# A change to a kernel

A Trainium2 kernel in Tile for eight cores. Each change is traced through the code before it is run; then its result is given, and at the end why.

## The inputs

From the reference program:

~~~python
kernel_name = 'mk_seq_postln_d2_jaxref_r8_db498f'
~~~

The reference program's inputs, by name, type and shape, before any split over the cores:

~~~text
L0_attn_x: bfloat16 [1, 1024, 256]
L0_attn_Wqkv: bfloat16 [256, 768]
L0_attn_bqkv: bfloat16 [768]
L0_attn_Wo: bfloat16 [256, 256]
L0_attn_bo: bfloat16 [256]
L0_ffn_w_gate: bfloat16 [256, 1024]
L0_ffn_w_up: bfloat16 [256, 1024]
L0_ffn_w_down: bfloat16 [1024, 256]
L1_attn_in_proj_w: bfloat16 [1024, 256]
L1_attn_conv_w: bfloat16 [512, 4]
L1_attn_conv_b: bfloat16 [512]
L1_attn_x_proj_w: bfloat16 [48, 512]
L1_attn_dt_proj_w: bfloat16 [512, 16]
L1_attn_dt_proj_b: bfloat16 [512]
L1_attn_A_log: bfloat16 [512, 16]
L1_attn_D: bfloat16 [512]
L1_attn_out_proj_w: bfloat16 [256, 512]
L1_ffn_gate_w: bfloat16 [16, 256]
L1_ffn_w_gate_up: bfloat16 [16, 256, 352]
L1_ffn_w_down: bfloat16 [16, 176, 256]
L1_ffn_shared_gate_up: bfloat16 [256, 704]
L1_ffn_shared_down: bfloat16 [352, 256]
~~~

## The kernel

This version passes the check below. Parts that the changes do not touch are left out, as marked.

~~~python
import numpy as np
import concourse.bass as bass
from concourse import mybir
AF = mybir.ActivationFunctionType
ALU = mybir.AluOpType
BF = mybir.dt.bfloat16
F16 = mybir.dt.float16
F32 = mybir.dt.float32
I32 = mybir.dt.int32
GROUPS = [list(range(8))]
EPS = 1e-5
MASK = -1e30
STEPS = [[0], [1], [2], [3], [4, 5], [6, 7]]
def input_shard_spec():
    return {"L1_attn_A_log": (("core_a", "core_b", "hbm"), None)}
def _tables():
    import ml_dtypes
    bf = ml_dtypes.bfloat16
    p = np.arange(128)
    mk = np.zeros((8, 128, 128), np.float32)
    for r in range(8):
        k = np.maximum(0, -((-(p - r)) // 8))
# ... lines 23 to 37 left out
            sel[64 + 8 * g + j, g, j, :] = 1.0
    selbc = np.zeros((128, 8, 16), np.float32)
    for base in (0, 32):
        for n in range(16):
            selbc[base + n, :, n] = 1.0
    sely = np.zeros((128, 4, 32), np.float32)
    for j in range(8):
        for n in range(16):
            for g in range(4):
                sely[16 * j + n, g, 8 * g + j] = 1.0
    hs = np.zeros((128, 8), np.float32)
    hs[np.arange(128), np.arange(128) // 16] = 1.0
    big = np.concatenate(
        [ident, mr.reshape(128, 32), hs, sel.reshape(128, 1024), selbc.reshape(128, 128), mx], axis=1
    )
    return mk.astype(bf), big.astype(bf), np.concatenate([ident, sely.reshape(128, 128)], 1).astype(np.float32)
def hi_view(ap2d):
    return ap2d.bitcast(BF).rearrange("p (n two) -> p n two", two=2)[:, :, 1]
def kernel(tc, ins, outs):
    nc = tc.nc
    V, S, G, T = nc.vector, nc.scalar, nc.gpsimd, nc.tensor
    out = outs[0]
    mk_np, big_np, idf_np = _tables()
    mk_d = nc.inline_tensor(mk_np, name="tab_mk")
    big_d = nc.inline_tensor(big_np, name="tab_big")
    idf_d = nc.inline_tensor(idf_np, name="tab_idf")
    pid = nc.sync.partition_id()
    with tc.sbuf_pool(name="w", bufs=1) as wp, tc.sbuf_pool(name="rot", bufs=3) as rp, tc.psum_pool(
        name="ps", bufs=5
    ) as pp:
        def ps(shape=(128, 512), dt=F32):
            return pp.tile(list(shape), dt, name="ps", tag="ps")
        def pacc(shape=(128, 4, 128), dt=F32):
            return pp.tile(list(shape), dt, name="pacc", tag="pacc", bufs=3)
        def sb(shape, dt, name):
            return wp.tile(list(shape), dt, name=name)
        order = tc.manual_schedule(engines={mybir.EngineType.PE})
        order.__enter__()
        acm = tc.sbuf_pool(name="attn", bufs=1)
        ap_ = acm.__enter__()
        def sa(shape, dt, name):
            return ap_.tile(list(shape), dt, name=name)
        ones = sb([128, 512], BF, "ones")
        V.memset(ones[:], 1.0)
        dma = nc.sync.dma_start
        x = ins["L0_attn_x"][0]
        xall = sa([128, 8, 256], BF, "xall")
        big = sb([128, 128 + 40 + 1024 + 128 + 240], BF, "big")
        wqkv = sa([128, 2, 768], BF, "wqkv")
        adma = nc.scalar.dma_start
        xown = sb([128, 256], BF, "xown")
        bkc = sb([128, 2], BF, "bkc")
        brow = sb([1, 768], BF, "brow")
        mk = sb([128, 128], BF, "mk")
        wqkv_d = ins["L0_attn_Wqkv"].rearrange("(k p) n -> p k n", p=128)
        for h in range(2):
            dma(out=xall[:, 2 * h : 2 * h + 2, :], in_=x[256 * h : 256 * h + 256].rearrange("(k p) c -> p k c", p=128))
        adma(out=big[:, 0:168], in_=big_d[:, 0:168])
        adma(out=wqkv[:, :, 0:256], in_=wqkv_d[:, :, 0:256])
        adma(out=wqkv[:, :, 256:512], in_=wqkv_d[:, :, 256:512])
        adma(out=brow[:], in_=ins["L0_attn_bqkv"].rearrange("(o n) -> o n", o=1))
        dma(out=xown[:], in_=x.rearrange("(i r) c -> r i c", r=8)[bass.ds(pid, 1)].rearrange("o i c -> (o i) c"))
        dma(out=xall[:, 4:8, :], in_=x[512:1024].rearrange("(k p) c -> p k c", p=128))
        dma(out=bkc[:], in_=ins["L0_attn_bqkv"][256:512].rearrange("(k p) -> p k", p=128))
        dma(out=mk[:], in_=mk_d[bass.ds(pid, 1)].rearrange("o p s -> (o p) s"))
        dma(out=wqkv[:, :, 512:768], in_=wqkv_d[:, :, 512:768])
        wg = sb([128, 2, 1024], BF, "wg")
        dma(out=wg[:], in_=ins["L0_ffn_w_gate"].rearrange("(k p) n -> p k n", p=128))
        wo = sa([128, 4, 256], BF, "wo")
        V.memset(wo[:], 0.0)
        bvq = sa([128, 4], BF, "bvq")
        V.memset(bvq[:], 0.0)
        bv_d = ins["L0_attn_bqkv"][512:768].rearrange("(c g e h) -> c e h g", c=2, g=4, e=2)
        for q in range(4):
            dma(out=bvq[32 * q : 32 * q + 16, :], in_=bv_d[q // 2, q % 2])
        wo_d = ins["L0_attn_Wo"].rearrange("(c g e h) m -> c e h g m", c=2, g=4, e=2)
        for c in range(2):
            for e in range(2):
                q = 2 * c + e
                for hl in range(2):
                    dma(out=wo[32 * q + 16 * hl : 32 * q + 16 * hl + 16, :, :], in_=wo_d[c, e])
        borow = sb([1, 256], BF, "borow")
        dma(out=borow[:], in_=ins["L0_attn_bo"].rearrange("(o n) -> o n", o=1))
        idf = sb([128, 256], F32, "idf")
        dma(out=idf[:], in_=idf_d[:, :])
        wu = sb([128, 2, 1024], BF, "wu")
        dma(out=wu[:], in_=ins["L0_ffn_w_up"].rearrange("(k p) n -> p k n", p=128))
        wd = sb([128, 2, 4, 256], BF, "wd")
        dma(out=wd[:], in_=ins["L0_ffn_w_down"].rearrange("(f p j) m -> p f j m", f=2, j=4))
        dma(out=big[:, 168:1560], in_=big_d[:, 168:1560])
        win = sb([128, 8, 256], BF, "win")
        for zz in range(2):
            for c in range(4):
                src = ins["L1_attn_in_proj_w"][512 * zz : 512 * zz + 512].rearrange(
                    "(s c a) k -> c s a k", c=4, a=16
                )
                dma(out=win[:, 4 * zz + c, :], in_=src[c])
        wout = sb([128, 2, 512], BF, "wout")
        dma(out=wout[:], in_=ins["L1_attn_out_proj_w"].rearrange("(k p) d -> p k d", p=128))
        xpw = sb([48, 512], BF, "xpw")
        dma(out=xpw[:], in_=ins["L1_attn_x_proj_w"][:, :])
        sgu = sb([128, 2, 704], BF, "sgu")
        dma(out=sgu[:], in_=ins["L1_ffn_shared_gate_up"].rearrange("(k p) n -> p k n", p=128))
        egu = sb([128, 2, 16, 352], BF, "egu")
        def load_egu(k):
            dma(out=egu[:, k], in_=ins["L1_ffn_w_gate_up"].rearrange("e (k p) n -> k p e n", p=128)[k])
        dtw = sb([128, 4, 16], BF, "dtw")
        for c in range(4):
            dma(out=dtw[:, c, :], in_=ins["L1_attn_dt_proj_w"].rearrange("(s c a) r -> c s a r", c=4, a=16)[c])
        load_egu(0)
        dtT = sb([81, 4, 128], BF, "dtT")
        for c in range(4):
            dma(
                out=dtT[80:81, c, :].rearrange("o (s a) -> o s a", a=16),
                in_=ins["L1_attn_dt_proj_b"].rearrange("(o s c a) -> c o s a", o=1, c=4, a=16)[c],
            )
        cwb = sb([128, 4, 4], BF, "cwb")
        cbb = sb([128, 2, 4], BF, "cbb")
        for c in range(4):
            dma(out=cwb[:, c, :], in_=ins["L1_attn_conv_w"].rearrange("(s c a) k -> c s a k", c=4, a=16)[c])
        load_egu(1)
        for c in range(4):
            dma(
                out=cbb[:, 0, c : c + 1],
                in_=ins["L1_attn_conv_b"].rearrange("(s c a o) -> c s a o", c=4, a=16, o=1)[c],
            )
            dma(out=cbb[:, 1, c : c + 1], in_=ins["L1_attn_D"].rearrange("(s c a o) -> c s a o", c=4, a=16, o=1)[c])
        alog = sb([128, 8], BF, "alog")
        dma(out=alog[:], in_=ins["L1_attn_A_log"].rearrange("(g j) n -> (j n) g", g=8))
        edn = sb([128, 22, 256], BF, "edn")
        dma(out=edn[:], in_=ins["L1_ffn_w_down"].rearrange("e i m -> (e i) m").rearrange("(k p) m -> p k m", p=128))
        gw = sb([16, 256], BF, "gw")
        dma(out=gw[:], in_=ins["L1_ffn_gate_w"][:, :])
        sdn = sb([128, 3, 256], BF, "sdn")
        dma(out=sdn[:, 0:2, :], in_=ins["L1_ffn_shared_down"][0:256].rearrange("(k p) n -> p k n", p=128))
        dma(out=sdn[0:96, 2, :], in_=ins["L1_ffn_shared_down"][256:352])
        ident = big[:, 0:128]
        mr = big[:, 128:160]
        hsel = big[:, 160:168]
        sel = big[:, 168:1192].rearrange("p (g m) -> p g m", g=8)
        selbc = big[:, 1192:1320]
        mxt = big[:, 1320:1560]
        identf = idf[:, 0:128]
        sely = idf[:, 128:256].rearrange("p (g m) -> p g m", g=4)
        ident16 = sb([128, 128], F16, "ident16")
        V.tensor_copy(ident16[:], ident)
        zeros = sb([1, 512], BF, "zeros")
        V.memset(zeros[:], 0.0)
        zq = sb([128, 32], BF, "zq")
        V.memset(zq[:], 0.0)
        warmact = sb([1, 1], F32, "warmact")
        mhalf = sb([128, 1], F32, "mhalf")
        G.memset(mhalf[:], -0.5)
        def layernorm(y, name):
            st = rp.tile([128, 6], F32, name=name + "st", tag="lnst")
            mv = rp.tile([128, 2], F32, name=name + "mv", tag="lnmv")
            ve = rp.tile([128, 1], F32, name=name + "ve", tag="lnve")
            rs = rp.tile([128, 1], F32, name=name + "rs", tag="lnrs")
            V.bn_stats(st[:], y)
            V.bn_aggr(mv[:], st[:])
            V.tensor_scalar(ve[:], mv[:, 1:2], EPS, None, ALU.add)
            G.tensor_tensor(rs[:], ve[:], mhalf[:], ALU.pow)
            return mv, rs
        def transpose_split(xn, dst_hi, dst_lo, pst):
            for k in range(2):
                T.transpose(pst[:, k, :], xn[:, 128 * k : 128 * k + 128], identf)
            S.copy(dst_hi, pst[:])
            V.tensor_tensor(dst_lo, pst[:], dst_hi, ALU.subtract)
        PE_ONLY = {mybir.EngineType.PE}
        xT = sa([128, 2, 1024], BF, "xT")
        xoT = sb([128, 2, 128], BF, "xoT")
        bkf = sb([128, 2], F32, "bkf")
        wq = sa([128, 2, 2, 256], BF, "wq")
        brq = sb([1, 2, 256], BF, "brq")
        qh = sa([128, 2, 2, 128], BF, "qh")
        ql = sa([128, 2, 2, 128], BF, "ql")
        kh = sa([128, 2, 1024], BF, "kh")
        kl = sa([128, 2, 1024], BF, "kl")
        vv = sa([128, 8, 16, 32], BF, "vv")
        def warm(n):
            p = ps()
            for _ in range(n):
                T.matmul(p[0:32, :], ones[:, 0:32], ones[:], start=True, stop=True)
        def keep(t_, start=False):
            for q in range(4):
                T.matmul(
                    t_[32 * q : 32 * q + 32, :], zq[:], ones[:], start=start, stop=True, skip_group_check=True
                )
        def xtrans(h):
            pt = (ps if h else pacc)((128, 2, 4, 128), BF)
            for b in range(4):
                for k in range(2):
                    T.transpose(pt[:, k, b, :], xall[:, 4 * h + b, 128 * k : 128 * k + 128], ident)
            for k in range(2):
                (V.tensor_copy if k + h == 0 else S.copy)(
                    xT[:, k, 512 * h : 512 * h + 512], pt[:, k].rearrange("p b s -> p (b s)")
                )
        def qtrans():
            pt = pacc((128, 2, 128), BF)
            for k in range(2):
                T.transpose(pt[:, k, :], xown[:, 128 * k : 128 * k + 128], ident)
            V.tensor_copy(xoT[:], pt[:])
        def qproj():
            pq = pacc((128, 2, 2, 128))
            for c in range(2):
                for e in range(2):
                    for k in range(2):
                        T.matmul(
                            pq[:, c, e, :], wq[:, k, e, 128 * c : 128 * c + 128], xoT[:, k, :], start=(k == 0), stop=False
                        )
                    T.matmul(
                        pq[:, c, e, :], brq[:, e, 128 * c : 128 * c + 128], ones[0:1, 0:128], start=False, stop=True
                    )
            S.copy(qh[:], pq[:])
            S.activation(qsq[:], qh[:].rearrange("p c e t -> p (c e t)"), AF.Square)
            V.tensor_tensor(ql[:], pq[:], qh[:], ALU.subtract)
        def kproj(c, h):
            p = ps()
            for k in range(2):
                T.matmul(
                    p[:],
                    wqkv[:, k, 256 + 128 * c : 384 + 128 * c],
                    xT[:, k, 512 * h : 512 * h + 512],
                    start=(k == 0),
                    stop=(k == 1),
                )
            hs = kh[:, c, 512 * h : 512 * h + 512]
            S.activation(hs, p[:], AF.Identity, bias=bkf[:, c : c + 1])
            V.scalar_tensor_tensor(
                kl[:, c, 512 * h : 512 * h + 512], p[:], bkf[:, c : c + 1], hs, ALU.add, ALU.subtract
            )
        def vproj(b2):
            p = ps((128, 2, 256))
            for b in range(2):
                kb = 2 * b2 + b
                for k in range(2):
                    T.matmul(
                        p[:, b, :], xT[:, k, 128 * kb : 128 * kb + 128], wqkv[:, k, 512:768], start=(k == 0), stop=(k == 1)
                    )
            dst = vv[:, 2 * b2 : 2 * b2 + 2]
            pv = p[:].rearrange("p b (h d) -> p b h d", d=16)
            S.copy(dst[:, :, :, 0:16], pv)
            V.tensor_tensor(dst[:, :, :, 16:32], pv, dst[:, :, :, 0:16], ALU.subtract)
        def scores(step, negm=None):
            banks = []
            for pair in ((0, 1), (2, 3)):
                banks += [ps(), ps()]
                off = 0
                for kb in step:
                    tt = 128 - 16 * kb
                    ks = slice(128 * kb, 128 * kb + 128)
                    qs = slice(16 * kb, 128)
                    def dst(g, c):
                        return banks[g][:, off + 2 * c * tt : off + 2 * (c + 1) * tt].rearrange("p (e t) -> p e t", e=2)
                    for c in range(2):
                        for n, (ka, qa) in enumerate(((kh, qh), (kl, qh), (kh, ql))):
                            for g in pair:
                                rows = slice(32 * g, 32 * g + 32)
                                first = n == 0 and off == 0 and c == 0
                                T.matmul(
                                    dst(g, c), ka[rows, c, ks], qa[rows, c, :, qs], start=first, stop=True,
                                    skip_group_check=not first,
                                )
                    for g in pair:
                        rows = slice(32 * g, 32 * g + 32)
                        T.matmul(
                            banks[g][:, off : off + 4 * tt].rearrange("p (q t) -> p q t", q=4)[:, :, 0:16],
                            mk[rows, :],
                            mr[rows, :].rearrange("p (o t) -> p o t", t=16)[:, 0:1, :].broadcast_to([32, 4, 16]),
                            start=False,
                            stop=True,
                            skip_group_check=True,
                        )
                    if negm is not None:
                        for c in range(2):
                            for g in pair:
                                T.matmul(
                                    dst(g, c),
                                    ones[32 * g : 32 * g + 2, 0:128],
                                    negm[32 * g : 32 * g + 2, 2 * c : 2 * c + 2, qs],
                                    start=False,
                                    stop=True,
                                    skip_group_check=True,
                                )
                    off += 4 * tt
            return banks
        def softnum(step, banks, n0, guard=None, between=None):
            pe = ap_.tile([128, 2048], F32, name="pe", tag="pe", bufs=3)
            pb = pe[:].bitcast(BF).rearrange("p (n two) -> p n two", two=2)
            for g in range(4):
                off = 0
                for kb in step:
                    tt = 128 - 16 * kb
                    def cut(t):
                        return t[:, 4 * off : 4 * off + 16 * tt].rearrange("p (q g t) -> p q g t", q=4, g=4)[:, :, g, :]
                    S.activation(
                        cut(pe[:]),
                        banks[g][:, off : off + 4 * tt].rearrange("p (q t) -> p q t", q=4),
                        AF.Exp,
                        scale=okk[:, kb : kb + 1] if guard is None else 1.0,
                    )
                    eng = G if (n0 + g) % 3 == 2 else V
                    eng.tensor_tensor(cut(pb[:, :, 0]), cut(pe[:]), cut(pb[:, :, 1]), ALU.subtract)
                    off += 4 * tt
                if between is not None:
                    between(g)
            return (pb,)
        def cuts(step, pb):
            off = 0
            for kb in step:
                tt = 128 - 16 * kb
                yield kb, pb[:, off : off + 16 * tt].rearrange("p (q g t) two -> p q g t two", q=4, g=4)
                off += 16 * tt
        def weighted(step, pb, po, pl):
            for kb, v in cuts(step, pb):
                for g in range(4):
                    for q in range(4):
                        T.matmul(
                            po[g // 2][32 * q : 32 * q + 32, g % 2, 16 * kb : 128, :],
                            vv[:, kb, 8 * (q // 2) + 2 * g + q % 2, :],
                            v[:, q, g],
                            start=(kb == 0 and g % 2 == 0),
                            stop=True,
                            skip_group_check=True,
                        )
            for kb, v in cuts(step, pb):
                for two in range(2):
                    for q in range(4):
                        T.matmul(
                            pl[32 * q : 32 * q + 32, 16 * kb : 128, :],
                            ones[:, 0:32],
                            v[:, q, :, :, two].rearrange("p g t -> p t g"),
                            start=(kb == 0 and two == 0),
                            stop=True,
                            skip_group_check=True,
                        )
        rec = rp.tile([128, 128, 4], F32, name="rec", tag="big", bufs=18)
        oT = rp.tile([128, 4, 128], F32, name="oT", tag="big", bufs=18)
        osum = rp.tile([128, 4, 128], F32, name="osum", tag="big", bufs=18)
        oTl = sb([128, 512], BF, "oTl")
        def acc_tiles():
            po = [pacc() for _ in range(2)]
            pl = pacc()
            return [
                t_[:].rearrange("p a x -> p (a x)").rearrange("p (g t two) -> p g t two", g=2, two=2) for t_ in po
            ], pl[:].rearrange("p a x -> p (a x)").rearrange("p (t g) -> p t g", g=4)
        def finish_cols(pl, kb):
            ts = slice(16 * kb, 16 * kb + 16)
            V.reciprocal(rec[:, ts], pl[:, ts])
        bkcol = bkc
        G.memset(wq[:], 0.0)
        G.memset(brq[:], 0.0)
        V.tensor_copy(bkf[:], bkcol[:])
        for e in range(2):
            for k in range(2):
                V.tensor_scalar(
                    wq[:, k, e, :].rearrange("p (h e d) -> p h e d", e=2, d=16)[:, :, e, :],
                    wqkv[:, k, 0:256].rearrange("p (h e d) -> p h e d", e=2, d=16)[:, :, e, :],
                    0.25,
                    None,
                    ALU.mult,
                )
            G.tensor_scalar(
                brq[:, e, :].rearrange("p (h e d) -> p h e d", e=2, d=16)[:, :, e, :],
                brow[:, 0:256].rearrange("p (h e d) -> p h e d", e=2, d=16)[:, :, e, :],
                0.25,
                None,
                ALU.mult,
            )
        bvb = sa([128, 4, 128], BF, "bvb")
        G.tensor_copy(bvb[:], bvq[:].rearrange("p (g o) -> p g o", o=1).broadcast_to([128, 4, 128]))
        qsq = sa([128, 512], BF, "qsq")
        ksq = sa([128, 2, 1024], BF, "ksq")
        qmax = sb([128, 1], F32, "qmax")
        kmax = sb([128, 8], F32, "kmax")
        okk = sb([128, 8], F32, "okk")
        okb = sb([128, 8], BF, "okb")
        cnt = sb([1, 8], F32, "cnt")
        csum = sb([1, 1], F32, "csum")
        flag = sb([1, 1], I32, "flag")
        def square_k(eng, k0, k1):
            ks = slice(128 * k0, 128 * k1)
            eng.tensor_tensor(ksq[:, :, ks], kh[:, :, ks], kh[:, :, ks], ALU.mult)
        def bound_q():
            p = ps((128, 2, 128))
            for e in range(2):
                T.matmul(
                    p[:], ones[:, 0:128], qsq[:].rearrange("p (c e t) -> p c e t", c=2, e=2)[:, :, e, :],
                    start=(e == 0), stop=(e == 1),
                )
            V.tensor_reduce(qmax[:], p[:], mybir.AxisListType.XY, ALU.max)
        def norm_k(k0, k1):
            p = ps()
            for kb in range(k0, k1):
                for c in range(2):
                    T.matmul(
                        p[:, 16 * kb + 8 * c : 16 * kb + 8 * c + 8], ksq[:, c, 128 * kb : 128 * kb + 128], hsel,
                        start=(kb == k0 and c == 0), stop=True, skip_group_check=True,
                    )
            V.tensor_reduce(
                kmax[:, k0:k1], p[:, 16 * k0 : 16 * k1].rearrange("p (k h) -> p k h", h=16), mybir.AxisListType.X, ALU.max
            )
        def check_k(k0, k1):
            V.tensor_scalar(okk[:, k0:k1], kmax[:, k0:k1], qmax[:], 5625.0, ALU.mult, ALU.is_le)
        def raise_flag():
            p = ps()
            T.matmul(p[0:1, 0:8], ones[:, 0:1], okb[:], start=True, stop=True)
            S.activation(cnt[:], p[0:1, 0:8], AF.Copy, accum_out=csum[:])
            G.tensor_scalar(flag[:], csum[:], 1023.5, None, ALU.is_lt)
        def late_check():
            norm_k(4, 8)
            check_k(4, 8)
            V.tensor_copy(okb[:], okk[:])
        warm(4)
        xtrans(0)
        warm(2)
        qtrans()
        warm(1)
        kproj(0, 0)
        kproj(1, 0)
        square_k(G, 0, 1)
        square_k(G, 1, 4)
        qproj()
        norm_k(0, 1)
        warm(2)
        bound_q()
        check_k(0, 1)
        def early_check():
            norm_k(1, 4)
            check_k(1, 4)
        x1 = sb([128, 256], F32, "x1")
        x2 = sb([128, 256], F32, "x2")
        def attend(extra=None, negm=None):
            po, pl = acc_tiles()
            extra = extra or {}
            pend = None
            aorder = tc.manual_schedule(engines={mybir.EngineType.Activation, mybir.EngineType.DVE})
            aorder.__enter__()
            for n, step in enumerate(STEPS):
                banks = scores(step, negm)
                def between(g):
                    for f in extra.get((n, g), ()):
                        f()
                    if n == 0 and g in (1, 3):
                        for _ in range(2):
                            keep(pl.rearrange("p t g -> p (t g)"), start=True)
                    if g == 1 and pend is not None:
                        weighted(*pend, po, pl)
                        if n < 5:
                            keep(pl.rearrange("p t g -> p (t g)"))
                    if g == 2 and pend is not None:
                        for kb in pend[0]:
                            finish_cols(pl, kb)
                pend = (step,) + softnum(step, banks, 4 * n, negm, between)
            weighted(*pend, po, pl)
            warm(2)
            py = ps((128, 256))
            T.matmul(py[:], ones[0:1, 0:128], borow[:], start=True, stop=True)
            for k in range(2):
                T.matmul(
                    py[:, 128 * k : 128 * k + 128], xoT[:, k, :], ident, start=False, stop=True, skip_group_check=True
                )
            for g in range(4):
                T.matmul(py[:], bvb[:, g, :], wo[:, g, :], start=False, stop=True, skip_group_check=True)
            oTf = oT[:].rearrange("p g t -> p (g t)")
            for i in range(2):
                S.copy(osum[:, 2 * i : 2 * i + 2], po[i][:, :, :, 0])
            for i in range(2):
                gs = slice(2 * i, 2 * i + 2)
                V.tensor_tensor(osum[:, gs], po[i][:, :, :, 1], osum[:, gs], ALU.add)
            for kb in pend[0]:
                finish_cols(pl, kb)
            for i in range(2):
                gs = slice(2 * i, 2 * i + 2)
                cs = slice(256 * i, 256 * i + 256)
                V.tensor_tensor(oT[:, gs], osum[:, gs], rec[:, :, gs].rearrange("p t g -> p g t"), ALU.mult)
                V.tensor_tensor(oTl[:, cs], oTf[:, cs], hi_view(oTf)[:, cs], ALU.subtract)
            for f in extra.get("end", ()):
                f()
            aorder.__exit__(None, None, None)
            for g in range(4):
                T.matmul(
                    py[:], hi_view(oTf)[:, 128 * g : 128 * g + 128], wo[:, g, :], start=False, stop=True,
                    skip_group_check=True,
                )
            for g in range(4):
                T.matmul(
                    py[:], oTl[:, 128 * g : 128 * g + 128], wo[:, g, :], start=False, stop=True, skip_group_check=True
                )
            warm(5)
            mv, rs = layernorm(py[:], "ln1")
            V.tensor_scalar(x1[:], py[:], mv[:, 0:1], rs[:], ALU.subtract, ALU.mult)
        def row_max():
            mt = ap_.tile([128, 4, 128], BF, name="mt")
            negm = ap_.tile([128, 4, 128], BF, name="negm")
            V.memset(mt[:], 0.0)
            for c in range(2):
                for e in range(2):
                    for g in range(4):
                        rows = slice(32 * g, 32 * g + 32)
                        mm = rp.tile([128, 2], F32, name="mm", tag="mm", bufs=2)
                        for h in range(2):
                            p = ps()
                            ks = slice(512 * h, 512 * h + 512)
                            for n, (ka, qa) in enumerate(((kh, qh), (kl, qh), (kh, ql))):
                                T.matmul(
                                    p[:], qa[rows, c, e, :], ka[rows, c, ks], start=(n == 0), stop=True,
                                    skip_group_check=(n > 0),
                                )
                            for b in range(4):
                                kb = 4 * h + b
                                T.matmul(
                                    p[:, 128 * b : 128 * b + 128],
                                    mxt[rows, 112 - 16 * kb : 240 - 16 * kb],
                                    mk[rows, :],
                                    start=False,
                                    stop=True,
                                    skip_group_check=True,
                                )
                            V.tensor_reduce(mm[:, h : h + 1], p[:], mybir.AxisListType.X, ALU.max)
                        V.tensor_tensor(mm[:, 0:1], mm[:, 0:1], mm[:, 1:2], ALU.max)
                        hi = mt[:, 2 * c + e, 32 * g : 32 * g + 1]
                        V.tensor_scalar(hi, mm[:, 0:1], -1.0, None, ALU.mult)
                        V.scalar_tensor_tensor(
                            mt[:, 2 * c + e, 32 * g + 1 : 32 * g + 2], mm[:, 0:1], -1.0, hi, ALU.mult, ALU.subtract
                        )
            pt = ps((128, 4, 128), BF)
            for i in range(4):
                T.transpose(pt[:, i, :], mt[:, i, :], ident)
            V.tensor_copy(negm[:], pt[:])
            return negm
        porder = tc.manual_schedule(engines={mybir.EngineType.Pool})
        porder.__enter__()
        attend(
            {
                (0, 0): [early_check],
                (0, 1): [lambda: vproj(0)],
                (0, 3): [lambda: xtrans(1)],
                (1, 1): [lambda: kproj(0, 1)],
                (1, 3): [lambda: kproj(1, 1), lambda: square_k(G, 4, 8)],
                (2, 1): [lambda: vproj(1)],
                (3, 0): [late_check],
                (3, 1): [lambda: vproj(2)],
                (4, 1): [lambda: vproj(3)],
                "end": [raise_flag],
            }
        )
        x1T = sb([128, 2, 2, 128], F16, "x1T")
        wgv = wg[:].rearrange("p k (f m j) -> p k f j m", f=2, j=4)
        wuv = wu[:].rearrange("p k (f m j) -> p k f j m", f=2, j=4)
        P4 = ((0, 0), (0, 1), (1, 0), (1, 1))
        def gate_up(f):
            pg = ps((128, 4, 128))
            pu = ps((128, 4, 128))
            for dstt, wv in ((pg, wgv), (pu, wuv)):
                for n, (hl, k) in enumerate(P4):
                    for j in range(4):
                        first = n == 0 and j == 0
                        T.matmul(
                            dstt[:, j, :], wv[:, k, f, j, :], x1T[:, hl, k, :], start=first, stop=True,
                            skip_group_check=not first,
                        )
            return pg, pu
        def sparse_act(f, pg, pu):
            sg = rp.tile([128, 4, 128], F32, name="sg", tag="big", bufs=18)
            h = rp.tile([128, 4, 128], F32, name="h", tag="big", bufs=18)
            kk = rp.tile([128, 4, 128], F32, name="kk", tag="big", bufs=18)
            S.activation(sg[:], pg[:], AF.Silu)
            V.tensor_tensor(h[:], sg[:], pu[:], ALU.mult)
            for j in range(4):
                V.tensor_scalar(
                    kk[:, j, :].bitcast(I32), h[:, j, :].bitcast(I32), 0x7FFFFFFC, 3 - j, ALU.bitwise_and, ALU.bitwise_or
                )
            kp = kk[:].rearrange("p (a b) t -> p a b t", b=2)
            mx = rp.tile([128, 2, 128], F32, name="mx", tag="mx", bufs=2)
            mn = rp.tile([128, 2, 128], F32, name="mn", tag="mn", bufs=2)
            V.tensor_tensor(mx[:], kp[:, :, 0, :], kp[:, :, 1, :], ALU.max)
            V.tensor_tensor(mn[:], kp[:, :, 0, :], kp[:, :, 1, :], ALU.min)
            t1 = rp.tile([128, 128], F32, name="t1", tag="t1", bufs=2)
            t2 = rp.tile([128, 128], F32, name="t2", tag="t2", bufs=2)
            V.tensor_tensor(t1[:], mx[:, 0, :], mx[:, 1, :], ALU.min)
            V.tensor_tensor(t2[:], mn[:, 0, :], mn[:, 1, :], ALU.max)
            V.tensor_tensor(t1[:], t1[:], t2[:], ALU.max)
            msk = rp.tile([128, 4, 128], F32, name="msk", tag="big", bufs=18)
            V.tensor_tensor(
                msk[:], kk[:], t1[:].rearrange("p (o t) -> p o t", o=1).broadcast_to([128, 4, 128]), ALU.is_ge
            )
            hm = rp.tile([128, 4, 128], F32, name="hm", tag="big", bufs=18)
            hl_ = rp.tile([128, 4, 128], BF, name="hl", tag="hl", bufs=2)
            (G if f == 0 else V).tensor_tensor(hm[:], h[:], msk[:], ALU.mult)
            hmf = hm[:].rearrange("p j t -> p (j t)")
            (G if f == 0 else V).tensor_tensor(hl_[:].rearrange("p j t -> p (j t)"), hmf, hi_view(hmf), ALU.subtract)
            return hi_view(hmf), hl_
        winT = sb([128, 2, 8, 128], BF, "winT")
        xpT = sb([128, 4, 80], BF, "xpT")
        xpp = sb([48, 4, 8, 16], BF, "xpp")
        woutT = sb([128, 4, 256], BF, "woutT")
        wop = sb([128, 2, 4, 8, 16], BF, "wop")
        gwT = sb([128, 2, 16], BF, "gwT")
        cw = sb([128, 4, 4], F32, "cw")
        cb = sb([128, 2, 4], F32, "cb")
        nega = sb([128, 8], F32, "nega")
        diag = sb([128, 4, 5, 128], BF, "diag")
        def prep_small():
            G.tensor_copy(cw[:], cwb[:])
            G.tensor_copy(cb[:], cbb[:])
        def prep_diag(eng, c):
            for k in range(4):
                eng.tensor_scalar(diag[:, c, k, :], ident, cw[:, c, k : k + 1], None, ALU.mult)
            eng.tensor_scalar(diag[:, c, 4, :], ident, cb[:, 0, c : c + 1], None, ALU.mult)
        def prep_win(k):
            pt = ps((128, 8, 128), BF)
            for b in range(8):
                T.transpose(pt[:, b, :], win[:, b, 128 * k : 128 * k + 128], ident)
            S.copy(winT[:, k], pt[:])
        def prep_xp():
            pt = pacc((128, 4, 48), BF)
            for c in range(4):
                T.transpose(pt[:, c, :], xpp[:, c].rearrange("e s a -> e (s a)"), ident[0:48, 0:48])
            for i in range(3):
                S.copy(xpT[:, :, 32 * i : 32 * i + 16], pt[:, :, 16 * ((i + 1) % 3) : 16 * ((i + 1) % 3) + 16])
            pt = pacc((16, 4, 128), BF)
            for c in range(4):
                T.transpose(pt[:, c, :], dtw[:, c, :], ident)
            S.copy(dtT[64:80], pt[:])
        def prep_out():
            pt = ps((128, 4, 256), BF)
            for c in range(4):
                for k in range(2):
                    T.transpose(pt[:, c, 128 * k : 128 * k + 128], wop[:, k, c].rearrange("p s a -> p (s a)"), ident)
            S.copy(woutT[:], pt[:])
            pt = ps((128, 2, 16), BF)
            for k in range(2):
                T.transpose(pt[:, k, :], gw[:, 128 * k : 128 * k + 128], ident[0:16, 0:16])
            S.activation(gwT[:], pt[:], AF.Copy, scale=0.5)
        prep_small()
# ... lines 674 to 677 left out
        def ffn(main):
# ... lines 679 to 685 left out
            if main:
                S.activation(nega[:], alog[:], AF.Exp)
                V.tensor_scalar(nega[:], nega[:], -1.0, None, ALU.mult)
            S.activation(warmact[:], mhalf[0:1], AF.Silu)
            pgu = [gate_up(f) for f in range(2)]
            acts = [sparse_act(0, *pgu[0])]
# ... lines 692 to 720 left out
            aorder.__exit__(None, None, None)
            mv, rs = layernorm(py[:], "ln2")
            V.tensor_scalar(x2[:], py[:], mv[:, 0:1], rs[:], ALU.subtract, ALU.mult)
        prep_diag(G, 0)
        prep_diag(G, 1)
# ... lines 726 to 752 left out
        def sm_(shape, dt, name):
            return mp.tile(list(shape), dt, name=name)
# ... lines 755 to 780 left out
        def zproj(c):
            dst = pz[:, c, :].rearrange("p (i r) -> p i r", r=8)
            for n, (hl, k) in enumerate(P4):
                T.matmul(dst, winT[:, k, 4 + c, :], rv[:, hl, k, 1:17, :], start=(n == 0), stop=(n == 3))
# ... lines 785 to 808 left out
        S.activation(zs[:], pz[:], AF.Silu)
        S.activation(warmact[:], mhalf[0:1], AF.Softplus)
        xah = hi_view(xa[:].rearrange("p c t -> p (c t)"))
        px = ps((128, 128))
# ... lines 813 to 826 left out
        dts = rp.tile([128, 4, 128], F32, name="dts", tag="big", bufs=18)
# ... lines 828 to 832 left out
        us = rp.tile([128, 4, 128], F32, name="us", tag="big", bufs=18)
        def flat(t):
            return t.rearrange("p c t -> p (c t)")
        S.copy(flat(dsnd[:, 0]), hi_view(flat(dts[:])))
        V.tensor_tensor(flat(dsnd[:, 1]), flat(dts[:]), hi_view(flat(dts[:])), ALU.subtract)
        V.tensor_tensor(us[:], dts[:], xa[:], ALU.mult)
        S.copy(flat(usnd[:, 0]), hi_view(flat(us[:])))
        S.activation(warmact[:], mhalf[0:1], AF.Exp)
        V.tensor_tensor(flat(usnd[:, 1]), flat(us[:]), hi_view(flat(us[:])), ALU.subtract)
        dall = sm_([128, 8, 128], BF, "dall")
# ... lines 843 to 870 left out
        for c in range(4):
            V.scalar_tensor_tensor(
                xdz[:, c, :], xa[:, c, :], cb[:, 1, c : c + 1], zs[:, c, :], ALU.mult, ALU.mult
            )
        V.tensor_tensor(xdzl[:], xdzf, hi_view(xdzf), ALU.subtract)
# ... lines 876 to 880 left out
        def bc_rep(h):
            for base, rep_ in ((0, brep), (32, crep)):
                p = ps()
                for hl in range(2):
                    T.matmul(
                        p[:].rearrange("p (r t) -> p r t", r=4),
                        selbc[base : base + 16, :],
                        bcall[base : base + 16, 4 * h : 4 * h + 4, hl, :],
                        start=(hl == 0),
                        stop=(hl == 1),
                    )
                S.copy(rep_[:, 512 * h : 512 * h + 512], p[:])
# ... lines 893 to 905 left out
        POOL_U = (4, 7, 10, 13)
        st = {}
        def bcast(n, rows):
            h, g = units[n]
            p = ps()
            T.matmul(p[:], sel[:, g, :], rows[:, 512 * h : 512 * h + 512], start=True, stop=True)
            return p
        def big(name):
            return rp.tile([128, 512], F32, name=name, tag="big", bufs=18)
        def do_spread(n):
            st[n, "p1"] = bcast(n, dfl)
            if n not in POOL_U:
                st[n, "p2"] = bcast(n, ufl)
        def do_pool_db(n):
            h, g = units[n]
            p = bcast(n, ufl)
            uc = big("uc")
            db = big("db")
            S.copy(uc[:], p[:])
            G.tensor_tensor(db[:], uc[:], brep[:, 512 * h : 512 * h + 512], ALU.mult)
            st[n, "db"] = db
        def do_exp(n):
            h, g = units[n]
            da = big("da")
            S.activation(da[:], st.pop((n, "p1"))[:], AF.Exp, scale=nega[:, g : g + 1])
            st[n, "da"] = da
        def do_db(n):
            h, g = units[n]
            if n not in POOL_U:
                db = big("db")
                V.tensor_tensor(db[:], st.pop((n, "p2"))[:], brep[:, 512 * h : 512 * h + 512], ALU.mult)
                st[n, "db"] = db
        def do_scan(n):
            h, g = units[n]
            hh = big("hs")
            V.tensor_tensor_scan(
                hh[:],
                st.pop((n, "da"))[:],
                st.pop((n, "db"))[:],
                0.0 if h == 0 else last[:, g : g + 1],
                ALU.mult,
                ALU.add,
            )
            prev[g] = hh
            if h == 0:
                S.copy(last[:, g : g + 1], hh[:, 511:512])
        def do_hc(n):
            h, g = units[n]
            hc = big("hc")
            (V if n == 15 else G).tensor_tensor(hc[:], prev[g][:], crep[:, 512 * h : 512 * h + 512], ALU.mult)
            st[n, "hc"] = hc
        def collect(n):
            h, g = units[n]
            q = 2 * h + g // 4
            T.matmul(
                pyvf[32 * q : 32 * q + 32, :],
                sely[:, g % 4, :],
                st.pop((n, "hc"))[:],
                start=(g % 4 == 0),
                stop=(g % 4 == 3),
                skip_group_check=True,
            )
# ... lines 968 to 1009 left out
        S.copy(ysb[:, 512:1024], pyvf[64:128, :])
        S.activation(warmact[:], mhalf[0:1], AF.Silu)
        warm(9)
        yrc = sm_([128, 4, 128], F32, "yrc")
# ... lines 1014 to 1019 left out
        py = pyo
        yg = rp.tile([128, 512], F32, name="yg", tag="big", bufs=18)
        ygl = sm_([128, 512], BF, "ygl")
        for i in range(2):
            cs = slice(256 * i, 256 * i + 256)
            V.tensor_tensor(yg[:, cs], flat(yrc[:])[:, cs], flat(zs[:])[:, cs], ALU.mult)
            V.tensor_tensor(ygl[:, cs], yg[:, cs], hi_view(yg[:])[:, cs], ALU.subtract)
        for i in range(2):
            for lo in range(2):
                for c in (2 * i, 2 * i + 1):
                    ts = slice(128 * c, 128 * c + 128)
                    lh = ygl[:, ts] if lo else hi_view(yg[:])[:, ts]
                    T.matmul(py[:], lh, woutT[:, c, :], start=False, stop=True, skip_group_check=True)
        warm(5)
        mv, rs = layernorm(py[:], "ln3")
        x3 = sb([128, 256], F32, "x3")
        V.tensor_scalar(x3[:], py[:], mv[:, 0:1], rs[:], ALU.subtract, ALU.mult)
        x3T = sb([128, 2, 2, 128], F16, "x3T")
        pt = ps((128, 2, 128))
# ... lines 1039 to 1055 left out
        py = pacc((128, 256))
        sgs = sb([128, 352], F32, "sgs")
        def shared():
            for k in range(2):
                T.matmul(pu[:, 0:352], x3T[:, 0, k, :], sgu[:, k, 352:704], start=(k == 0), stop=(k == 1))
            S.activation(sgs[:], pg[:, 0:352], AF.Silu)
        def shared_mult():
            V.tensor_tensor(hmo[:, 2816:3168], sgs[:], pu[:, 0:352], ALU.mult)
        shared()
        den = sb([128, 16], F32, "den")
        V.tensor_scalar(den[:], th[:], 1.0, None, ALU.add)
        V.reciprocal(den[:], den[:])
        shared_mult()
        ex = sb([128, 16], F32, "ex")
        sm = sb([128, 1], F32, "sm")
        V.scalar_tensor_tensor(ex[:], th[:], -1.0, den[:], ALU.add, ALU.mult, accum_out=sm[:])
        rsm = sb([128, 1], F32, "rsm")
        V.reciprocal(rsm[:], sm[:])
        comb = sb([128, 16], F32, "comb")
        V.scalar_tensor_tensor(comb[:], plg[:], top[:, 1:2], ex[:], ALU.is_ge, ALU.mult)
        V.tensor_scalar(comb[:], comb[:], rsm[:], None, ALU.mult)
        def expert(e):
            p = pacc((128, 512)) if e % 4 == 2 else ps()
            for k in range(2):
                T.matmul(p[:, 0:352], x3T[:, 0, k, :], egu[:, k, e, :], start=(k == 0), stop=(k == 1))
            se = rp.tile([128, 176], F32, name="se", tag="se", bufs=3)
            S.activation(se[:], p[:, 0:176], AF.Silu)
            V.scalar_tensor_tensor(
                hmo[:, 176 * e : 176 * e + 176], se[:], comb[:, e : e + 1], p[:, 176:352], ALU.mult, ALU.mult
            )
        xb = [(128 * i, 128, edn[:, i, :]) for i in range(22)]
# ... lines 1087 to 1089 left out
        def turn(b):
            blk = batches[b]
            pt = ps((128, 8, 128), BF)
            hT = mp.tile([128, 8, 128], BF, name="hT", tag="hT", bufs=5)
# ... lines 1094 to 1105 left out
        def down(b):
            for i, (c0, w, wt) in enumerate(batches[b]):
                T.matmul(py[:], hTs[b][0:w, i, :], wt[0:w], start=False, stop=True, skip_group_check=True)
# ... lines 1109 to 1116 left out
        after = {
            3: [lambda: turn(0)],
            5: [lambda: down(0)],
            6: [lambda: turn(1)],
            8: [lambda: down(1)],
            11: [lambda: turn(2)],
# ... lines 1123 to 1130 left out
        torder.__exit__(None, None, None)
        mv, rs = layernorm(py[:], "ln4")
        x4 = sb([128, 256], BF, "x4")
        V.tensor_scalar(x4[:], py[:], mv[:, 0:1], rs[:], ALU.subtract, ALU.mult)
        fin = sm_([128, 8, 256], BF, "fin")
        with tc.collective(replica_groups=GROUPS, shared_outs=[fin[:]], sems=2) as cc:
# ... lines 1137 to 1151 left out
~~~

## The check

Each version is built for the chip and then run in the instruction-level simulator with its race detector on. The run must end, and the outputs must be finite and agree with the reference within bounds. A version can fail by a data race, a semaphore race, a deadlock, NaN or inf, wrong values, a read of memory that it has not written, or a refusal by the build. The simulator fills memory that was never written with NaN and refuses most reads of bytes that still belong to an earlier tile. Tile gives a tile its slot at its first write; tiles of one tag take their slots in the order in which the code first writes them, while other ready work may be reordered; a deadlock over slots is found when the kernel is built.

## Change 1, to the kernel above

~~~diff
--- before.py
+++ after.py
@@ -195,8 +195,7 @@
             rs = rp.tile([128, 1], F32, name=name + "rs", tag="lnrs")
             V.bn_stats(st[:], y)
             V.bn_aggr(mv[:], st[:])
-            V.tensor_scalar(ve[:], mv[:, 1:2], EPS, None, ALU.add)
-            G.tensor_tensor(rs[:], ve[:], mhalf[:], ALU.pow)
+            G.tensor_scalar(rs[:], mv[:, 1:2], EPS, -0.5, ALU.add, ALU.pow)
             return mv, rs
         def transpose_split(xn, dst_hi, dst_lo, pst):
             for k in range(2):
~~~

### Trace

1. The diff has one hunk, inside `layernorm`. It removes `V.tensor_scalar(ve[:], mv[:, 1:2], EPS, None, ALU.add)` and `G.tensor_tensor(rs[:], ve[:], mhalf[:], ALU.pow)`. It adds `G.tensor_scalar(rs[:], mv[:, 1:2], EPS, -0.5, ALU.add, ALU.pow)`. Buffers touched: `rs` (tag `lnrs`), `mv` (tag `lnmv`), `ve` (tag `lnve`, still declared, now never accessed), and `mhalf` (one reader fewer). No PSUM bank and no explicit semaphore is named.

2. Operand legality on Pool. `mv` is `rp.tile([128, 2], F32 ...)` and `rs` is `rp.tile([128, 1], F32 ...)`, and `rp` is `tc.sbuf_pool(name="rot", bufs=3)`. Both are therefore in SBUF, so the rule that GpSimd cannot touch PSUM is not met. `mv[:, 1:2]` starts 4 bytes into the row, a multiple of the fp32 element size. Input and output are both [128, 1]. The PSUM argument `y` is read only by `V.bn_stats(st[:], y)`, which stays on the Vector engine.

3. Is a Pool `tensor_scalar` with immediates accepted? The kernel issues `G.tensor_scalar(brq..., 0.25, None, ALU.mult)` and `G.tensor_scalar(flag[:], csum[:], 1023.5, None, ALU.is_lt)`, so the instruction exists there with one immediate. A two-operation form with two immediates appears on Vector: `0x7FFFFFFC, 3 - j, ALU.bitwise_and, ALU.bitwise_or`. `ALU.pow` on Pool is used by the removed `tensor_tensor`. What is new is pow as the second operation of a Pool `tensor_scalar`. The Trainium skill does not say whether that pairing is refused; each part is separately present in the printed code, and nothing printed rejects the combination. This remains a small residual uncertainty.

4. Argument order. `V.tensor_scalar(x1[:], py[:], mv[:, 0:1], rs[:], ALU.subtract, ALU.mult)` shows the order out, in, scalar1, scalar2, op0, op1. The new call gives (var + 1e-5) and then pow with -0.5. Is the exponent possibly reversed, as -0.5 to the power of the sum? The same convention makes op0 `in - mean` and op1 `that * rs`, so the running value is the left operand. In the removed line `ve` is the left operand of pow and `mhalf`, memset to -0.5, the right. The results agree. For var = 1, both give about 0.999995; for var = 0, both give about 316.2. EPS is positive and variance is non-negative, so no NaN arises from pow. Rounding of the add in fp32 is the same to within a last place.

5. Ordering across engines. Before, the chain was Vector bn_aggr, Vector add, Pool pow, Vector normalize. Now Pool reads `mv[:, 1:2]` straight after `V.bn_aggr(mv[:], st[:])`. Is that read ordered? Tile tracks read-after-write on tiles and emits the wait from Vector to Pool. The final Vector `tensor_scalar` reads `rs`, so the Pool-to-Vector wait is generated as before. Both Vector and Pool only read `mv` afterwards.

6. Slot rotation. Four calls occur: `ln1`, `ln2`, `ln3`, `ln4`. With bufs=3, `lnmv` slots run 0, 1, 2, 0. At `ln4` the `lnmv` slot of `ln1` is reused; its last accessors are the Pool instruction and the `x1` normalize. The release depends on all accessors, so the Pool read is included. The `x1` write completed before `x2`, so no cycle appears. The `lnrs` slots follow the same pattern.

7. The unused `ve`. `ve = rp.tile(... tag="lnve")` is now never written. A slot is taken at first write, so it takes none and nothing reads it; a NaN read cannot occur. Could a tile with no accessor be refused at build? `bkcol = bkc` is only an alias, so it offers no precedent. The printed lines hold no check that refuses it, and with no accessor there is no dependency for its release to wait on.

8. Pool program order. Inside its region, `porder = tc.manual_schedule(engines={mybir.EngineType.Pool})` keeps Pool in code order. The replacement sits where the removed Pool instruction sat, and still one Pool instruction is issued per call. It waits on bn_aggr, an ancestor of the removed add, so no new wait direction enters and no deadlock arises. Cross-core Pool staleness does not apply either: each core reads its own 16 partitions, written by Vector. `mhalf` is still read by `warmact` activations.

9. Weighing: the riskiest new access is the Pool read of `mv[:, 1:2]` right after `V.bn_aggr(mv[:], st[:])`. It closes because that line writes the tile and Tile orders the read behind it. The arithmetic is equivalent, the tiles are all SBUF fp32, and Pool order is unchanged. What remains is a possible refusal of add-then-pow on Pool or of the idle tile, neither supported by the printed lines. The forecast is a pass.

Verdict before the run: it passes the check (chance of passing: 88 in 100).

### Result

The version was refused by the build.

~~~text
AssertionError: tensor_scalar on nc.gpsimd: op0=add and op1=pow must each be one of bypass, add, subtract, mult, max, min, is_equal, is_gt, is_ge, is_le, is_lt, the Pool engine's TENSOR_SCALAR op set (neuron-cc: NCC_IXCG966 "Instruction engine check failed (Pool)"; a bit-vector op pair is a Vector-engine-only form there, NCC_IBIR766). not_equal and the bit-vector ops run on nc.vector.tensor_scalar; divide, pow, mod and abs_max on neither engine's tensor_scalar
~~~

## Trying a fix

The build refuses a `tensor_scalar` on `nc.gpsimd` with op0=add and op1=pow. Its list for the Pool engine holds add but not pow, and the message adds that neither engine's `tensor_scalar` takes pow. The one printed line with this pair is the new `G.tensor_scalar(rs[:], mv[:, 1:2], EPS, -0.5, ALU.add, ALU.pow)` in `layernorm`. Step 3 met the pairing but let it through; the pow of the removed line was legal as a `tensor_tensor`, a different instruction. A repair can carry pow by `tensor_tensor` again, with `mhalf` as exponent, while the add stays off Vector, as the change intended. Moving the call to Vector would be refused too. The other printed Pool `tensor_scalar` calls use mult or is_lt and need no mending.

~~~diff
--- before.py
+++ after.py
@@ -196,5 +196,6 @@
             V.bn_stats(st[:], y)
             V.bn_aggr(mv[:], st[:])
-            G.tensor_scalar(rs[:], mv[:, 1:2], EPS, -0.5, ALU.add, ALU.pow)
+            G.tensor_scalar(ve[:], mv[:, 1:2], EPS, None, ALU.add)
+            G.tensor_tensor(rs[:], ve[:], mhalf[:], ALU.pow)
             return mv, rs
         def transpose_split(xn, dst_hi, dst_lo, pst):
~~~

Add alone is in the Pool list, and the pow line is the one that passed before. `ve` is written again before it is read. Both Pool instructions cover 128 partitions from partition 0, so each core reads only what it wrote itself, and Tile adds any wait. The count of Pool instructions per call is two instead of one, with no new slot and no reversed wait, and the arithmetic is that of the original. A later build refusal seems unlikely. Chance of passing: 96 in 100.

The patched version passed the check.

The run confirms that the builder takes the add in Pool's `tensor_scalar` and pow in `tensor_tensor`, and that the outputs hold in the simulator; the patched version was not run on a chip. The text before the run said that each core reads only what it wrote itself; that holds for `ve` between the two Pool instructions, but the add also reads `mv[:, 1:2]`, which Vector wrote and for which Tile adds the wait. The patch cures the fault. It keeps the add off the Vector engine and gives up the fusion: two Pool instructions per call, with `ve` and its `lnve` slots in use again. No second place needs mending.

## Why change 1 failed

The rule comes from the message: a `tensor_scalar` must take both its operations from the set of the engine that runs it, and `pow` is in neither engine's set. Before the change, the add stood alone in Vector's `tensor_scalar`, and the power ran as a `tensor_tensor`, to which the quoted set does not apply. There the exponent is a tensor operand, `mhalf`, memset to -0.5.

On a chip. The build refuses this version, so no program exists and nothing reaches a chip.

The trace in hindsight. Step 3 went wrong. It noted that "`ALU.pow` on Pool is used by the removed `tensor_tensor`" and went on to "each part is separately present in the printed code". That carried an operation from one instruction to another. The message does not object to the two immediates. The operation set belongs to the instruction and engine together.

The printed code gave a hint: it spent an `mhalf` tile and a second instruction on a constant exponent, and no `tensor_scalar` in the printed kernel uses pow.

Step 9 repeated the error as "neither supported by the printed lines". Step 6 says "Four calls occur", but four is the number of printed call sites of `layernorm`. Two of them stand inside `attend` and `ffn`, and further calls of those functions may be in the lines left out, so its slot order is not settled by the printed code. The refusal does not turn on it. The unwritten `ve` of step 7 is not named by the message. Whether it alone would build is not shown, since the patched version writes `ve` again.

To carry over. When a change fuses operations into one `tensor_scalar`, check each operation against that instruction's set on that engine; pow accepted by Pool's `tensor_tensor` does not make it legal in `tensor_scalar`.
